# A change to a kernel

A Trainium2 kernel in raw Bass. Each change is traced through the code before it is run; then its result is given, and at the end why.

## The kernel

This version passes the check below. Parts that the changes do not touch are left out, as marked.

~~~python
from contextlib import ExitStack
import concourse.bass as bass
from concourse import mybir
ALU = mybir.AluOpType
ACT = mybir.ActivationFunctionType
AX = mybir.AxisListType
F32 = mybir.dt.float32
BF16 = mybir.dt.bfloat16
I32 = mybir.dt.int32
P = 128
N = 6250
E = 100000
D = 128
NBLK = -(-N // P)
# ... lines 15 to 17 left out
BASES = 4
# ... lines 19 to 45 left out
    def sb(name, shape, dt=F32):
        return ctx.enter_context(nc.sbuf_tensor(f"{phase}_{name}", shape, dt))
    def ps(name, shape, dt=F32):
        return ctx.enter_context(nc.psum_tensor(f"{phase}_{name}", shape, dt))
    def sem(name):
        semaphore = nc.alloc_semaphore(f"{phase}_{name}")
        k.semaphores.append(semaphore)
        return semaphore
    return sb, ps, sem
def load_blocks(nc, engine, chunk, count):
    _, regs = nc.values_load_multi_w_load_instructions(
        chunk, engines=[engine], min_val=0, max_val=NBLK - 1,
        skip_runtime_bounds_check_because="the table is clamped to the last block")
    return regs
def mark(nc, onehots, count, number):
    chunks, width = onehots.shape[1], onehots.shape[2]
# ... lines 62 to 70 left out
        sb, ps, sem = tools(nc, k, ctx, "const")
        pool_step = sem("pool_step")
        made = sem("made")
        block = ctx.enter_context(nc.Block())
# ... lines 75 to 87 left out
        def _(dve):
            dve.wait_ge(made, 1)
            nc.vector.tensor_copy(k.identb[:], k.ident[:])
            nc.vector.tensor_copy(k.countb[:], k.count[:])
def load_edges(nc, k, key, fields, rec, keys, prepare):
    with ExitStack() as ctx:
        sb, ps, sem = tools(nc, k, ctx, prepare)
        raw = sb("raw", [P, len(fields) + 1, EC], I32)
        hi = sb("hi", [P, EC], I32)
        lo = sb("lo", [P, EC], I32)
        padded = sem("padded")
        loaded = sem("loaded")
        step = sem("step")
        rest = E - EMAIN * P
        block = ctx.enter_context(nc.Block())
        @block.sync
        def _(sp):
            sp.wait_ge(padded, 1)
            for n, field in enumerate([key, *fields]):
                tile = raw[:, n, :] if field.dtype == I32 else raw[:, n, :].bitcast(F32)
                sp.dma_start(tile[:, 0:EMAIN],
                             field[0:EMAIN * P].rearrange("(p c) -> p c", p=P)).then_inc(loaded, 16)
                sp.dma_start(tile[0:rest, EMAIN:EMAIN + 1],
                             field[EMAIN * P:E].rearrange("(p c) -> p c", c=1)).then_inc(loaded, 16)
# ... lines 112 to 129 left out
        sb, ps, sem = tools(nc, k, ctx, name)
# ... lines 131 to 133 left out
        block = ctx.enter_context(nc.Block())
        @block.vector
        def _(dve):
            nc.vector.memset(pad[:, :, 0:1], -1.0)
            nc.vector.memset(pad[:, :, 1:4], 0.0).then_inc(filled, 1)
        @block.sync
        def _(sp):
            sp.wait_ge(filled, 1)
            for table in tables:
                sp.dma_start(table[LEAD:LEAD + NSLOT, :].rearrange("(p c) f -> p (c f)", p=P),
                             pad[:].rearrange("p c f -> p (c f)")).then_inc(stored, 16)
                sp.dma_start(table[0:LEAD, :], pad[0:1, 0, :]).then_inc(stored, 16)
            sp.wait_ge(stored, 32 * len(tables))
def histogram(nc, k, keys, counts, name):
    with ExitStack() as ctx:
        sb, ps, sem = tools(nc, k, ctx, name)
        batch = 2 * G
        steps = EC // batch // 2
# ... lines 152 to 154 left out
        total = ps("total", [HIS, P])
# ... lines 156 to 158 left out
        block = ctx.enter_context(nc.Block())
# ... lines 160 to 184 left out
        sb, ps, sem = tools(nc, k, ctx, name)
# ... lines 186 to 197 left out
        turned = ps("turned", [P, P])
# ... lines 199 to 203 left out
        block = ctx.enter_context(nc.Block())
        @block.gpsimd
        def _(pool):
            nc.gpsimd.iota(chunk_no[:], [[1, CH]], base=0, channel_multiplier=0,
                           allow_small_or_imprecise_dtypes=True).then_inc(numbered, 1)
# ... lines 209 to 249 left out
        sb, ps, sem = tools(nc, k, ctx, name)
# ... lines 251 to 261 left out
        turned = ps("turned", [HIS, 2, 2 * G, P], BF16)
# ... lines 263 to 266 left out
        turned_ok = sem("turned_ok")
# ... lines 268 to 277 left out
        block = ctx.enter_context(nc.Block())
# ... lines 279 to 376 left out
        sb, ps, sem = tools(nc, k, ctx, name)
# ... lines 378 to 383 left out
        turned = ps("turned", [P, 8, 512])
        loaded = sem("loaded")
        found = sem("found")
        flagged = sem("flagged")
        turned_ok = sem("turned_ok")
        done = sem("done")
        stored = sem("stored")
        block = ctx.enter_context(nc.Block())
# ... lines 392 to 394 left out
        def _(sp):
            sp.dma_start(lst[:], chunk_major(LEAD)).then_inc(loaded, 16)
            sp.dma_start(prev[:], chunk_major(LEAD - 1)).then_inc(loaded, 16)
            sp.wait_ge(flagged, 2)
            sp.dma_start(breaks[0:NSLOT].rearrange("(q p e) -> p q e", q=QT, e=P), breaks_sb[:]).then_inc(stored, 16)
            sp.dma_start(breaks[NSLOT:NSLOT + P].rearrange("(a b) -> a b", a=1), end[:]).then_inc(stored, 16)
            sp.wait_ge(stored, 32)
# ... lines 402 to 442 left out
        sb, ps, sem = tools(nc, k, ctx, name)
        total = sb("total", [P, NBLK, D])
# ... lines 445 to 456 left out
        block = ctx.enter_context(nc.Block())
        @block.scalar
        def _(act):
            with act.Fori(0, ROUNDS) as i:
                for s in range(SLOTS):
                    act.wait_ge(summed, i * SLOTS + s + 1)
                    nc.scalar.copy(ring[:, s, :], o.other[:, bass.ds((i * SLOTS + s) * G, G)]).then_inc(listed, 1)
        @block.gpsimd
        def _(pool):
            with pool.Fori(0, ROUNDS) as i:
                for s in range(SLOTS):
                    pool.wait_ge(listed, i * SLOTS + s + 1)
                    pool.sem_inc(running, 1)
                    for g in range(G):
                        nc.gpsimd.indirect_dma_start(rows[:, s, g, :], None, table_in,
                                                     bass.IndirectOffsetOnAxis(ap=ring[:, s, g:g + 1], axis=0),
                                                     ).then_inc(got[s], 16)
# ... lines 474 to 511 left out
        def _(sp):
            sp.wait_ge(added, GROUPS * G + 2 * G)
            sp.dma_start(table_out.rearrange("(b p) f -> p b f", p=P), total[:]).then_inc(stored, 16)
            sp.wait_ge(stored, 16)
def segment_maximum(nc, k, o, breaks, heads, scores, minus, keep, name):
    strips = P // heads
    width = CH // strips
    length = width * P
    with ExitStack() as ctx:
        sb, ps, sem = tools(nc, k, ctx, name)
# ... lines 522 to 524 left out
        piece = sb("piece", [P, 2, P])
        column = sb("column", [P, 4])
        row = sb("row", [1, 2, P])
# ... lines 528 to 530 left out
        turned = ps("turned", [P, 2, 512])
        small = ps("small", [P, 2, 512])
        back = ps("back", [P, 2, 512])
        loaded = sem("loaded")
        copied = sem("copied")
        turned_ok = sem("turned_ok")
# ... lines 537 to 541 left out
        used = sem("used")
# ... lines 543 to 545 left out
        block = ctx.enter_context(nc.Block())
        @block.sync
        def _(sp):
            for s in range(strips):
                sp.dma_start(brk[s * heads:(s + 1) * heads, :],
                             breaks[s * length:(s + 1) * length + 1].rearrange("(a l) -> a l", a=1)
                             .to_broadcast([heads, length + 1])).then_inc(loaded, 16)
# ... lines 553 to 649 left out
NBD = NBLK + NBLK % 2
# ... lines 651 to 654 left out
        sb, ps, sem = tools(nc, k, ctx, name)
# ... lines 656 to 660 left out
        turned = ps("turned", [P, 2, 2 * G, P], BF16)
        own = ps("own", [P, 2, G, D])
# ... lines 663 to 668 left out
        turned_ok = sem("turned_ok")
        copied = sem("copied")
# ... lines 671 to 674 left out
        steps = 3 if extra else 1
        block = ctx.enter_context(nc.Block())
# ... lines 677 to 797 left out
        sb, ps, sem = tools(nc, k, ctx, name)
        raised = sem("raised")
        block = ctx.enter_context(nc.Block())
        @block.scalar
        def _(act):
            for t in tensors:
                nc.scalar.activation(t[:], t[:], ACT.Exp).then_inc(raised, 1)
        @block.vector
        def _(dve):
            if begins is not None:
                dve.wait_ge(raised, len(tensors))
                t = tensors[-1]
                nc.vector.tensor_tensor(t[:], t[:], begins[:, 0:CH].rearrange("p (c a) -> p c a", a=1)
                                        .to_broadcast([P, CH, t[:].shape[2]]), ALU.mult)
def sum_pass(nc, k, o, store, weights, extras, total, name):
    extra_w = sum(t[:].shape[2] for t in extras)
    width = extra_w + (D if store is not None else 0)
    with ExitStack() as ctx:
        sb, ps, sem = tools(nc, k, ctx, name)
# ... lines 817 to 821 left out
        loaded = [sem(f"loaded{s}") for s in range(SLOTS)]
# ... lines 823 to 827 left out
        block = ctx.enter_context(nc.Block())
        if store is not None:
            @block.sync
            def _(sp):
                with sp.Fori(0, ROUNDS) as i:
                    for s in range(SLOTS):
                        sp.wait_ge(weighed, i * SLOTS + s + 1)
                        sp.dma_start(values[:, s, :], store[bass.ds(i * SLOTS + s, 1), :, :]
                                     .rearrange("a p f -> p (a f)")).then_inc(loaded[s], 16)
# ... lines 837 to 904 left out
def weigh_and_sum(nc, k, o, index, table, spread, total, name):
    heads = 8
    row = 2 * D + heads
    with ExitStack() as ctx:
        sb, ps, sem = tools(nc, k, ctx, name)
# ... lines 910 to 918 left out
        turned = ps("turned", [P, 2, 2 * G, P], BF16)
        own = ps("own", [P, 2, G, D])
# ... lines 921 to 925 left out
        turned_ok = sem("turned_ok")
        copied = sem("copied")
# ... lines 928 to 935 left out
        block = ctx.enter_context(nc.Block())
# ... lines 937 to 1006 left out
        def _(dve):
            def hot(n, b):
                mark(nc, onehot[:, b, :, :], k.count, o.place[:, bass.ds(n * G, G)]).then_inc(hot_ok, 1)
            def add(n, b, blocks, g):
                dve.wait_ge(added, n * G + g + 2 * G)
                here = total[:, bass.ds(blocks[g], 1), :]
# ... lines 1013 to 1017 left out
            def a_round(i, first):
                for s in range(SLOTS):
# ... lines 1020 to 1043 left out
                    nc.vector.tensor_tensor(score[:, b, :, :], score[:, b, :, :], rows[:, s, :, 2 * D:row],
                                            ALU.subtract).then_inc(d, 1)
# ... lines 1046 to 1053 left out
                    nc.vector.tensor_tensor(
# ... lines 1055 to 1057 left out
                        .to_broadcast([P, G, heads, D // heads]), ALU.mult).then_inc(weighed, 1)
# ... lines 1059 to 1061 left out
                blocks = load_blocks(nc, dve.engine, o.block[:, n * G:(n + 1) * G], G)
                for g in range(G):
                    add(n, n % 2, blocks, g)
HEADS1, HEADS2, HEADS3 = 8, 4, 8
# ... lines 1066 to 1071 stand in the diff
        count[0] += 1
# ... lines 1073 to 1078 stand in the diff
        w = sb("w", [P, len(pairs), D])
        turned = ps("turned", [P, 512])
        loaded = sem("loaded")
        turned_ok = sem("turned_ok")
        block = ctx.enter_context(nc.Block())
        @block.sync
        def _(sp):
            for n, (_, source) in enumerate(pairs):
                sp.dma_start(w[:, n, :], source).then_inc(loaded, 16)
        @block.tensor
        def _(pe):
            pe.wait_ge(loaded, 16 * len(pairs))
            for n in range(len(pairs)):
                last = nc.tensor.transpose(turned[:, n * D:(n + 1) * D], w[:, n, :], k.ident[:])
            last.then_inc(turned_ok, 1)
        @block.vector
        def _(dve):
            dve.wait_ge(turned_ok, 1)
            for n, (out, _) in enumerate(pairs):
                nc.vector.tensor_copy(out, turned[:, n * D:(n + 1) * D])
def load_all(nc, k, pairs, name):
    with ExitStack() as ctx:
        sb, ps, sem = tools(nc, k, ctx, name)
        loaded = sem("loaded")
        block = ctx.enter_context(nc.Block())
        @block.sync
        def _(sp):
            for out, source in pairs:
                sp.dma_start(out, source).then_inc(loaded, 16)
            sp.wait_ge(loaded, 16 * len(pairs))
def row_on_all(vector):
    return vector.rearrange("(a f) -> a f", a=1).to_broadcast([P, vector.shape[0]])
def split_parts(nc, k, source, spread, at, name):
# ... lines 1112 to 1127 stand in the diff
        square = sb("square", [P, 2, PIECE, D])
        mean = sb("mean", [P, NBD])
        var = sb("var", [P, NBD])
        root = sb("root", [P, NBD])
        scale = sb("scale", [P, NBD])
# ... lines 1133 to 1136 left out
        step = sem("step")
        scaled = sem("scaled")
        stored = sem("stored")
        block = ctx.enter_context(nc.Block())
        spread = lambda t, n: t[:, n * PIECE:(n + 1) * PIECE].rearrange("p (b a) -> p b a", a=1).to_broadcast([P, PIECE, D])
        @block.vector
        def _(dve):
            chain = in_steps(dve, step)
            dve.sem_inc(summed, 2)
            for n in range(PIECES):
                here = x[:, n * PIECE:(n + 1) * PIECE, :]
# ... lines 1148 to 1150 left out
                nc.vector.tensor_tensor(here, here, spread(mean, n), ALU.subtract).then_inc(centred, 1)
# ... lines 1152 to 1155 left out
            dve.wait_ge(summed, PIECES + 2)
# ... lines 1157 to 1159 left out
            for n in range(PIECES):
                here = x[:, n * PIECE:(n + 1) * PIECE, :]
                nc.vector.tensor_tensor(here, here, spread(scale, n), ALU.mult).then_inc(scaled, 1)
        @block.scalar
        def _(act):
            for n in range(PIECES):
                act.wait_ge(centred, n + 1)
                act.wait_ge(summed, n + 1)
                nc.scalar.activation(square[:, n % 2, :, :], x[:, n * PIECE:(n + 1) * PIECE, :],
                                     ACT.Square).then_inc(squared, 1)
            act.wait_ge(step, 2 * PIECES + 1)
            nc.scalar.activation(root[:], var[:], ACT.Sqrt).then_inc(deviated, 1)
        if out is not None:
            @block.sync
            def _(sp):
                full = NBLK - 1
                sp.wait_ge(scaled, PIECES)
                sp.dma_start(out[0:full * P, :].rearrange("(b p) f -> p b f", p=P), x[:, 0:full, :]).then_inc(stored, 16)
                sp.dma_start(out[full * P:N, :], x[0:TAIL, full, :]).then_inc(stored, 16)
                sp.wait_ge(stored, 32)
def polynomial(nc, k, hops, weights, name):
# ... lines 1181 to 1190 stand in the diff
        turned_ok = sem("turned_ok")
        copied = sem("copied")
        mixed = sem("mixed")
        added = sem("added")
        block = ctx.enter_context(nc.Block())
# ... lines 1196 to 1246 stand in the diff
        sb, ps, sem = tools(nc, k, ctx, name)
        kind_i = sb("kind_i", [P, NBD], I32)
        kind = sb("kind", [P, NBD])
        comp = sb("comp", [P, TYPES, 4 * BASES])
        is_type = sb("is_type", [P, 2, NBD])
        part = sb("part", [P, 2, NBD, 4 * BASES])
        step = sem("step")
        padded = sem("padded")
        loaded = sem("loaded")
        full = NBLK - 1
        block = ctx.enter_context(nc.Block())
        @block.sync
        def _(sp):
            for n, c in enumerate(comps):
                sp.dma_start(comp[:, :, n * BASES:(n + 1) * BASES],
                             c.rearrange("(a t) b -> a t b", a=1).to_broadcast([P, TYPES, BASES])).then_inc(loaded, 16)
# ... lines 1263 to 1268 left out
        def _(dve):
            chain = in_steps(dve, step)
# ... lines 1271 to 1281 left out
def relation_weights(nc, k, att, msg, pri, att_sb, msg_sb, name):
    head = D // HEADS1
    with ExitStack() as ctx:
        sb, ps, sem = tools(nc, k, ctx, name)
        priority = sb("priority", [P, TYPES * HEADS1])
        cleared = sem("cleared")
        loaded = sem("loaded")
        block = ctx.enter_context(nc.Block())
        @block.vector
        def _(dve):
            nc.vector.memset(att_sb[:], 0.0)
            nc.vector.memset(msg_sb[:], 0.0).then_inc(cleared, 1)
            dve.wait_ge(loaded, 16 * (2 * HEADS1 + 1))
            a = att_sb[:].rearrange("p t (h j) -> p (t h) j", h=HEADS1)
            nc.vector.scalar_tensor_tensor(out=a, in0=a, scalar=float(head) ** -0.5,
                                           in1=priority[:].rearrange("p (t a) -> p t a", a=1)
                                           .to_broadcast([P, TYPES * HEADS1, head]), op0=ALU.mult, op1=ALU.mult)
        @block.sync
        def _(sp):
            sp.dma_start(priority[:], row_on_all(pri.rearrange("t h -> (t h)"))).then_inc(loaded, 16)
            sp.wait_ge(cleared, 1)
            for source, out in ((att, att_sb), (msg, msg_sb)):
# ... lines 1304 to 1311 stand in the diff
    step(2, 0, None)
    with engine.Fori(0, (NBD - 4) // 2) as i:
        step(i * 2 + 3, 1, i * 16 + 16)
        step(i * 2 + 4, 0, i * 16 + 16)
    step(NBD - 1, 1, 16 * (NBD // 2 - 1))
def relation_tables(nc, k, bases, att_sb, msg_sb, mix, queries, table, name):
    with ExitStack() as ctx:
        sb, ps, sem = tools(nc, k, ctx, name)
        w = sb("w", [P, 3, BASES * D])
        x = sb("x", [P, 2, D])
        xt = sb("xt", [P, 2, P])
        scaled = sb("scaled", [P, 4, D])
# ... lines 1324 to 1326 left out
        turned = ps("turned", [P, 4, P])
        based = ps("based", [P, 3, BASES, D])
        related = ps("related", [P, 4, 4, D])
        loaded = sem("loaded")
        own = sem("own")
        turned_x = sem("turned_x")
        xt_ok = sem("xt_ok")
        based_ok = sem("based_ok")
        mixed = sem("mixed")
# ... lines 1336 to 1339 left out
        left = sem("left")
        right = sem("right")
        stored = [sem("stored0"), sem("stored1")]
        block = ctx.enter_context(nc.Block())
# ... lines 1344 to 1359 left out
        def _(act):
            def own_rows(n, b):
                act.wait_ge(turned_x, n + 1)
                nc.scalar.copy(x[:, b, :], k.x[:, bass.ds(n, 1), :]).then_inc(own, 1)
            def take_turned(n, b):
                act.wait_ge(turned_x, n + 3)
                nc.scalar.copy(xt[:, b, :], turned[:, 0, :]).then_inc(xt_ok, 1)
# ... lines 1367 to 1384 left out
        def _(pe):
# ... lines 1386 to 1394 left out
            def step(n, b, saved):
# ... lines 1396 to 1413 left out
                for j in range(2):
                    turn = nc.tensor.transpose(turned[:, 2 + j, :], kv[:, j, :], k.ident[:])
# ... lines 1416 to 1421 left out
            pe.wait_ge(left, NBD - 1)
# ... lines 1423 to 1425 left out
        def _(dve):
# ... lines 1427 to 1431 left out
            def step(n, b, saved):
                for basis in range(BASES):
                    for j, out in enumerate((queries[:, bass.ds(n, 1), :], kv[:, 0:1, :], kv[:, 1:2, :])):
                        part = based[:, j:j + 1, basis, :]
                        by = mix[:, bass.ds(n, 1), j * BASES + basis:j * BASES + basis + 1].rearrange("p a b -> p (a b)")
                        if basis == 0:
                            dve.wait_ge(based_ok, n * 3 + 1 + j)
                            if j > 0 and not at(n, 0):
                                dve.wait_ge(turned_kv, n)
                            made = nc.vector.tensor_scalar(out, part, by, None, ALU.mult)
                        else:
                            dve.wait_ge(d, n * 12 + (basis - 1) * 3 + j + 1)
                            made = nc.vector.scalar_tensor_tensor(out=out, in0=part, scalar=by, in1=out,
                                                                  op0=ALU.mult, op1=ALU.add)
                        made.then_inc(d, 1)
                dve.wait_ge(d, n * 12 + 12)
                dve.sem_inc(mixed, 1)
                if not at(n, 0):
                    take_rows(n - 1, 1 - b, saved)
# ... lines 1451 to 1466 stand in the diff
        step = sem("step")
        own = sem("own")
# ... lines 1469 to 1474 stand in the diff
        @block.sync
        def _(sp):
            sp.dma_start(w[:].rearrange("p (b o) -> p b o", b=BASES), base.rearrange("b (i o) -> i b o", o=D)).then_inc(loaded, 16)
            sp.dma_start(wl[:], loop_w).then_inc(loaded, 16)
# ... lines 1479 to 1513 stand in the diff
            den = total[:, 0:NBLK, D:D + HEADS1]
            chain(nc.vector.tensor_single_scalar(den, den, TINY, ALU.max))
# ... lines 1516 to 1601 stand in the diff
        sb, ps, sem = tools(nc, k, ctx, name)
        pair = sb("pair", [P, PIECE, D])
        step = sem("step")
        block = ctx.enter_context(nc.Block())
        @block.vector
        def _(dve):
            chain = in_steps(dve, step)
            for n in range(PIECES):
                here = slice(n * PIECE, (n + 1) * PIECE)
                flat = pair[:].rearrange("p b f -> p (b f)")
                chain(nc.vector.tensor_tensor(pair[:], left[:, here, :], right[:, here, :], ALU.add))
                chain(nc.vector.scalar_tensor_tensor(out=flat, in0=flat, scalar=0.2, in1=flat, op0=ALU.mult, op1=ALU.max))
# ... lines 1614 to 1618 left out
def attention_output(nc, k, total, left_table, bias, name):
    with ExitStack() as ctx:
        sb, ps, sem = tools(nc, k, ctx, name)
        left = sb("left", [P, NBLK, D])
        bias_row = sb("bias_row", [P, D])
        den = sb("den", [P, NBLK, HEADS2])
        alone = sb("alone", [P, NBLK, HEADS2])
        loaded = sem("loaded")
        step = sem("step")
        block = ctx.enter_context(nc.Block())
        head = D // HEADS2
        @block.sync
        def _(sp):
            sp.dma_start(left[:], left_table[0:NP, :].rearrange("(b p) f -> p b f", p=P)).then_inc(loaded, 16)
            sp.dma_start(bias_row[:], row_on_all(bias)).then_inc(loaded, 16)
        @block.vector
        def _(dve):
            chain = in_steps(dve, step)
# ... lines 1637 to 1654 left out
def value_rows(nc, k, total, values, table, name):
    with ExitStack() as ctx:
        sb, ps, sem = tools(nc, k, ctx, name)
        rows = sb("rows", [P, NBLK, D + HEADS3])
        rden = sb("rden", [P, NBLK, HEADS3])
        step = sem("step")
        made = sem("made")
        stored = sem("stored")
        block = ctx.enter_context(nc.Block())
        head = D // HEADS3
        @block.vector
        def _(dve):
            chain = in_steps(dve, step)
# ... lines 1668 to 1675 left out
        def _(sp):
            sp.wait_ge(made, HEADS3)
            sp.dma_start(table[0:NP, D:2 * D + HEADS3].rearrange("(b p) f -> p b f", p=P), rows[:]).then_inc(stored, 16)
            sp.wait_ge(stored, 16)
def load_nodes(nc, k, x, hops, name):
    with ExitStack() as ctx:
        sb, ps, sem = tools(nc, k, ctx, name)
        cleared = sem("cleared")
        loaded = sem("loaded")
        full = NBLK - 1
        block = ctx.enter_context(nc.Block())
        @block.vector
        def _(dve):
            nc.vector.memset(k.x[:], 0.0).then_inc(cleared, 1)
        @block.sync
        def _(sp):
            sp.wait_ge(cleared, 1)
            sp.dma_start(k.x[:, 0:full, :], x[0:full * P, :].rearrange("(b p) f -> p b f", p=P)).then_inc(loaded, 16)
            sp.dma_start(k.x[0:TAIL, full, :], x[full * P:N, :]).then_inc(loaded, 16)
            for h in range(3):
                sp.dma_start(hops[h][NP:NPD, :].rearrange("(b p) f -> p b f", p=P),
                             k.x[:, NBLK:NBD, :]).then_inc(loaded, 16)
            sp.wait_ge(loaded, 80)
def typed_rows(nc, k, o, name):
    with ExitStack() as ctx:
        sb, ps, sem = tools(nc, k, ctx, name)
        block = ctx.enter_context(nc.Block())
        @block.vector
        def _(dve):
            nc.vector.scalar_tensor_tensor(out=o.typed[:], in0=o.typed[:], scalar=float(NPD), in1=o.other[:],
                                           op0=ALU.mult, op1=ALU.add)
def graph_network(nc, a, out):
    k = Shared()
    k.semaphores = []
    with ExitStack() as ctx:
        def sb(name, shape, dt=F32):
            return ctx.enter_context(nc.sbuf_tensor(f"k_{name}", shape, dt))
        def dram(name, shape, dt=F32):
            return nc.dram_tensor(name, shape, dt, kind="Internal").ap()
        k.ident = sb("ident", [P, P])
        k.identb = sb("identb", [P, P], BF16)
        k.before = sb("before", [P, P])
        k.count = sb("count", [P, P])
# ... lines 1719 to 1721 left out
        mix = sb("mix", [P, NBD, 4 * BASES])
# ... lines 1723 to 1732 left out
        hops = [dram(f"hops{h}", [NPD, D]) for h in range(3)]
# ... lines 1734 to 1743 left out
        for o, n, key, fields in ((by_src, "src", a["src"], [a["dst"], a["edge_weight"]]),
                                  (by_dst, "dst", a["dst"], [a["src"], a["edge_type_8"]])):
            with ExitStack() as sort:
                def tmp(name, shape, dt=F32):
                    return sort.enter_context(nc.sbuf_tensor(f"{n}_sort_{name}", shape, dt))
                o.block_base = tmp("block_base", [P, CH])
                with ExitStack() as early:
                    def tmp2(name, shape, dt=F32):
                        return early.enter_context(nc.sbuf_tensor(f"{n}_sort_{name}", shape, dt))
# ... lines 1753 to 1771 left out
        with ExitStack() as layer:
            scores = layer.enter_context(nc.sbuf_tensor("l1_scores", [P, CH, HEADS1], F32))
            with ExitStack() as first:
                spread = first.enter_context(nc.sbuf_tensor("l1_spread", [P, NBD, 3, D], BF16))
                with ExitStack() as dense:
                    def tmp(name, shape, dt=F32):
                        return dense.enter_context(nc.sbuf_tensor(f"l1_{name}", shape, dt))
# ... lines 1779 to 1797 left out
        with ExitStack() as layer:
            scores = layer.enter_context(nc.sbuf_tensor("l2_scores", [P, CH, HEADS2], F32))
            loops = layer.enter_context(nc.sbuf_tensor("l2_loops", [P, CH, HEADS2], F32))
            with ExitStack() as first:
                def tmp(name, shape, dt=F32):
                    return first.enter_context(nc.sbuf_tensor(f"l2_{name}", shape, dt))
# ... lines 1804 to 1888 left out
    for name, value in inputs.items():
# ... lines 1890 to 1897 left out
~~~

## The check

Each version is built for the chip and then run in the instruction-level simulator with its race detector on. The run must end, and the outputs must be finite and agree with the reference within bounds. A version can fail by a data race, a semaphore race, a deadlock, NaN or inf, wrong values, a read of memory that it has not written, or a refusal by the build. The simulator fills memory that was never written with NaN and refuses most reads of bytes that still belong to an earlier tile. The race detector takes semaphore waits and drains, with what follows from them, as order. Queue order serves between TensorE's matmuls and transposes, except in the row-tile case below; on another engine it does not order a compute instruction's write after an earlier compute instruction's read, whatever the distance. It also counts as data races, when nothing orders them, two engines on one PSUM bank and 32-partition quadrant, reads included; two matmuls from different row tiles of one tiling mode into one bank and quadrant; and two Pool instructions in which different Q7 cores both read or both write the same 16 partitions, the cores being counted from each operand's start partition. A wait on an engine's compute instruction covers its earlier compute instructions. Most reads of SBUF or PSUM bytes last written under another tensor's name are refused, padding included.

## Change 1, to the kernel above

~~~diff
--- before.py
+++ after.py
@@ -1066,6 +1066,9 @@
 PIECE = 10
 PIECES = NBD // PIECE
 assert PIECES * PIECE == NBD
+BATCH = 5
+BATCHES = NBD // BATCH
+assert BATCHES * BATCH == NBD and BATCHES % 2 == 0
 def in_steps(engine, step):
     count = [0]
     def take(instruction):
@@ -1073,6 +1076,8 @@
         instruction.then_inc(step, 1)
         engine.wait_ge(step, count[0])
     return take
+def at(n, value):
+    return isinstance(n, int) and n == value
 def turn_weights(nc, k, pairs, name):
     with ExitStack() as ctx:
         sb, ps, sem = tools(nc, k, ctx, name)
@@ -1112,16 +1117,27 @@
     width = source.shape[2]
     with ExitStack() as ctx:
         sb, ps, sem = tools(nc, k, ctx, name)
-        step = sem("step")
-        block = ctx.enter_context(nc.Block())
-        @block.vector
-        def _(dve):
-            chain = in_steps(dve, step)
-            for part in range(3):
-                out = spread[:, :, part, at:at + width]
-                chain(nc.vector.tensor_copy(out, source))
-                if part < 2:
-                    chain(nc.vector.tensor_tensor(source, source, out, ALU.subtract))
+        rounded = sem("rounded")
+        left = sem("left")
+        pieces = [slice(n * PIECE, (n + 1) * PIECE) for n in range(PIECES)]
+        block = ctx.enter_context(nc.Block())
+        @block.scalar
+        def _(act):
+            for part in range(2):
+                for n, piece in enumerate(pieces):
+                    if part > 0:
+                        act.wait_ge(left, n + 1)
+                    nc.scalar.copy(spread[:, piece, part, at:at + width], source[:, piece, :]).then_inc(rounded, 1)
+        @block.vector
+        def _(dve):
+            for part in range(2):
+                for n, piece in enumerate(pieces):
+                    dve.wait_ge(rounded, part * PIECES + n + 1)
+                    nc.vector.tensor_tensor(source[:, piece, :], source[:, piece, :],
+                                            spread[:, piece, part, at:at + width], ALU.subtract).then_inc(left, 1)
+            for n, piece in enumerate(pieces):
+                dve.wait_ge(left, PIECES + n + 1)
+                nc.vector.tensor_copy(spread[:, piece, 2, at:at + width], source[:, piece, :])
 def layernorm(nc, k, x, out, name):
     with ExitStack() as ctx:
         sb, ps, sem = tools(nc, k, ctx, name)
@@ -1181,10 +1197,10 @@
     with ExitStack() as ctx:
         sb, ps, sem = tools(nc, k, ctx, name)
         w = sb("w", [P, 4, D])
-        z = sb("z", [P, 2, 4, D])
+        z = sb("z", [P, 2, 4, BATCH, D])
         zt = sb("zt", [P, 2, 4, P])
         turned = ps("turned", [P, 2, 4, P])
-        y = ps("y", [P, 2, 512])
+        y = ps("y", [P, 2, 1024])
         loaded_w = sem("loaded_w")
         loaded = [sem("loaded0"), sem("loaded1")]
         own = sem("own")
@@ -1196,51 +1212,67 @@
         @block.sync
         def _(sp):
             sp.dma_start(w[:], weights.rearrange("t p f -> p t f")).then_inc(loaded_w, 16)
-            with sp.Fori(0, NBD // 2) as i:
+            with sp.Fori(0, BATCHES // 2) as i:
                 for b in range(2):
                     n = i * 2 + b
-                    sp.wait_ge(turned_ok, n + 1)
+                    sp.wait_ge(turned_ok, n * BATCH + BATCH)
                     for h in range(3):
-                        sp.dma_start(z[:, b, 1 + h, :], hops[h][bass.ds(n * P, P), :]).then_inc(loaded[b], 16)
+                        sp.dma_start(z[:, b, 1 + h, :, :], hops[h][bass.ds(n * BATCH * P, BATCH * P), :]
+                                     .rearrange("(j p) f -> p j f", p=P)).then_inc(loaded[b], 16)
         @block.scalar
         def _(act):
-            act.sem_inc(copied, 1)
-            with act.Fori(0, NBD // 2) as i:
+            act.sem_inc(copied, 2)
+            with act.Fori(0, BATCHES // 2) as i:
                 for b in range(2):
                     n = i * 2 + b
-                    act.wait_ge(turned_ok, n + 1)
-                    nc.scalar.copy(z[:, b, 0, :], k.x[:, bass.ds(n, 1), :]).then_inc(own, 1)
-                    act.wait_ge(turned_ok, n + 3)
-                    act.wait_ge(mixed, n + 1)
-                    nc.scalar.copy(zt[:, b, :, :], turned[:, b, :, :]).then_inc(copied, 1)
+                    act.wait_ge(turned_ok, n * BATCH + BATCH)
+                    nc.scalar.copy(z[:, b, 0, :, :], k.x[:, bass.ds(n * BATCH, BATCH), :]).then_inc(own, 1)
+                    for j in range(BATCH):
+                        c = (b * BATCH + j) % 2
+                        act.wait_ge(turned_ok, n * BATCH + j + 2 * BATCH + 1)
+                        act.wait_ge(mixed, n * BATCH + j + 1)
+                        nc.scalar.copy(zt[:, c, :, :], turned[:, c, :, :]).then_inc(copied, 1)
         @block.tensor
         def _(pe):
-            pe.sem_inc(turned_ok, 2)
+            def turn(n, m, b, j):
+                if j == 0:
+                    pe.wait_ge(own, n + 1)
+                c = (b * BATCH + j) % 2
+                pe.wait_ge(copied, m + 1)
+                for t in range(4):
+                    last = nc.tensor.transpose(turned[:, c, t, :], z[:, b, t, j, :], k.ident[:])
+                last.then_inc(turned_ok, 1)
+            def multiply(m, b, j):
+                c = (b * BATCH + j) % 2
+                pe.wait_ge(copied, m + 3)
+                for t in range(4):
+                    last = nc.tensor.matmul(y[:, b, j * D:(j + 1) * D], zt[:, c, t, :], w[:, t, :], start=(t == 0),
+                                            stop=(t == 3))
+                last.then_inc(mixed, 1)
+            pe.sem_inc(turned_ok, 2 * BATCH)
             pe.sem_inc(mixed, 2)
             pe.wait_ge(loaded_w, 16)
-            with pe.Fori(0, NBD // 2) as i:
+            with pe.Fori(0, BATCHES // 2) as i:
                 for b in range(2):
                     n = i * 2 + b
+                    m = n * BATCH
                     pe.wait_ge(loaded[b], i * 48 + 48)
-                    pe.wait_ge(own, n + 1)
-                    pe.wait_ge(copied, n + 1)
-                    for t in range(4):
-                        last = nc.tensor.transpose(turned[:, b, t, :], z[:, b, t, :], k.ident[:])
-                    last.then_inc(turned_ok, 1)
-                    pe.wait_ge(copied, n + 2)
                     pe.wait_ge(added, n + 1)
-                    for t in range(4):
-                        last = nc.tensor.matmul(y[:, b, 0:D], zt[:, b, t, :], w[:, t, :], start=(t == 0), stop=(t == 3))
-                    last.then_inc(mixed, 1)
+                    turn(n, m, b, 0)
+                    for j in range(1, BATCH):
+                        turn(n, m + j, b, j)
+                        multiply(m + (j - 1), b, j - 1)
+                    multiply(m + (BATCH - 1), b, BATCH - 1)
         @block.vector
         def _(dve):
             dve.sem_inc(added, 2)
-            with dve.Fori(0, NBD // 2) as i:
+            with dve.Fori(0, BATCHES // 2) as i:
                 for b in range(2):
                     n = i * 2 + b
-                    dve.wait_ge(mixed, n + 3)
-                    here = k.x[:, bass.ds(n, 1), :]
-                    nc.vector.scalar_tensor_tensor(out=here, in0=y[:, b:b + 1, 0:D], scalar=float(D) ** -0.5, in1=here,
+                    dve.wait_ge(mixed, n * BATCH + BATCH + 2)
+                    here = k.x[:, bass.ds(n * BATCH, BATCH), :]
+                    nc.vector.scalar_tensor_tensor(out=here, in0=y[:, b, 0:BATCH * D].rearrange("p (j f) -> p j f", j=BATCH),
+                                                   scalar=float(D) ** -0.5, in1=here,
                                                    op0=ALU.mult, op1=ALU.add).then_inc(added, 1)
 def type_weights(nc, k, node_type, comps, mix, name):
     with ExitStack() as ctx:
@@ -1304,8 +1336,6 @@
                 for h in range(HEADS1):
                     sp.dma_start(out[h * head:(h + 1) * head, :, h * head:(h + 1) * head],
                                  source[:, h, :, :].rearrange("t i j -> i t j")).then_inc(loaded, 16)
-def at(n, value):
-    return isinstance(n, int) and n == value
 def in_blocks(engine, step):
     step(0, 0, None)
     step(1, 1, None)
@@ -1451,16 +1481,18 @@
             in_blocks(dve, step)
             take_rows(NBD - 1, 1, 16 * (NBD // 2 - 1))
 def relation_output(nc, k, total, base, loop_w, bias, mix, name):
+    pairs = NBD // 2
     with ExitStack() as ctx:
         sb, ps, sem = tools(nc, k, ctx, name)
         w = sb("w", [P, BASES * D])
         wl = sb("wl", [P, D])
         bias_row = sb("bias_row", [P, D])
-        inputs = sb("inputs", [P, 2, 2, D])
-        turned_sb = sb("turned_sb", [P, 2, 2, P])
-        mixed = sb("mixed", [P, 2, D])
+        inputs = sb("inputs", [P, 2, 2, 2, D])
+        by = sb("by", [P, 2, 2, BASES])
+        turned_sb = sb("turned_sb", [P, 2, 4, P])
+        mixed = sb("mixed", [P, 2, 2, D])
         turned = ps("turned", [P, 2, 4, P])
-        based = ps("based", [P, 2, BASES, D])
+        based = ps("based", [P, 2, 2, BASES, D])
         looped = ps("looped", [P, 2, 512])
         loaded = sem("loaded")
         normed = sem("normed")
@@ -1469,6 +1501,7 @@
         turned_ok = sem("turned_ok")
         copied = sem("copied")
         based_ok = sem("based_ok")
+        weights = sem("weights")
         d = sem("d")
         done = sem("done")
         block = ctx.enter_context(nc.Block())
@@ -1479,35 +1512,51 @@
             sp.dma_start(bias_row[:], row_on_all(bias)).then_inc(loaded, 16)
         @block.scalar
         def _(act):
-            act.wait_ge(normed, NBLK)
-            act.sem_inc(copied, 1)
-            with act.Fori(0, NBD // 2) as i:
-                for b in range(2):
-                    n = i * 2 + b
-                    act.wait_ge(turned_ok, n + 1)
-                    nc.scalar.copy(inputs[:, b, 0, :], total[:, bass.ds(n, 1), 0:D])
-                    nc.scalar.copy(inputs[:, b, 1, :], k.x[:, bass.ds(n, 1), :]).then_inc(own, 1)
-                    act.wait_ge(turned_ok, n + 3)
-                    act.wait_ge(based_ok, n + 1)
-                    nc.scalar.copy(turned_sb[:, b, :, :], turned[:, b, 0:2, :]).then_inc(copied, 1)
+            def own_rows(n, b):
+                act.wait_ge(normed, n * 2 + 2)
+                act.wait_ge(turned_ok, n + 1)
+                nc.scalar.copy(inputs[:, b, 0, :, :], total[:, bass.ds(n * 2, 2), 0:D])
+                nc.scalar.copy(inputs[:, b, 1, :, :], k.x[:, bass.ds(n * 2, 2), :]).then_inc(own, 1)
+            def a_pair(n, b, last=False):
+                if not last:
+                    own_rows(n + 1, 1 - b)
+                act.wait_ge(turned_ok, n + 3)
+                act.wait_ge(based_ok, n + 1)
+                nc.scalar.copy(turned_sb[:, b, :, :], turned[:, b, :, :]).then_inc(copied, 1)
+                act.wait_ge(done, n + 1)
+                nc.scalar.copy(by[:, b, :, :], mix[:, bass.ds(n * 2, 2), 3 * BASES:4 * BASES]).then_inc(weights, 1)
+            act.sem_inc(copied, 2)
+            own_rows(0, 0)
+            with act.Fori(0, pairs // 2) as i:
+                a_pair(i * 2, 0)
+                a_pair(i * 2 + 1, 1)
+            a_pair(pairs - 1, 0, True)
         @block.tensor
         def _(pe):
+            def turn(n, b):
+                pe.wait_ge(own, n + 1)
+                pe.wait_ge(copied, n + 1)
+                for j in range(4):
+                    last = nc.tensor.transpose(turned[:, b, j, :], inputs[:, b, j // 2, j % 2, :], k.ident[:])
+                last.then_inc(turned_ok, 1)
+            def a_pair(n, b, last=False):
+                if not last:
+                    turn(n + 1, 1 - b)
+                pe.wait_ge(copied, n + 3)
+                pe.wait_ge(done, n + 1)
+                for j in range(2):
+                    nc.tensor.matmul(based[:, b, j, :, :], turned_sb[:, b, j, :], w[:], start=True, stop=True)
+                    product = nc.tensor.matmul(looped[:, b, j * D:(j + 1) * D], turned_sb[:, b, 2 + j, :], wl[:],
+                                               start=True, stop=True)
+                product.then_inc(based_ok, 1)
             pe.sem_inc(turned_ok, 2)
             pe.sem_inc(based_ok, 2)
             pe.wait_ge(loaded, 48)
-            with pe.Fori(0, NBD // 2) as i:
-                for b in range(2):
-                    n = i * 2 + b
-                    pe.wait_ge(own, n + 1)
-                    pe.wait_ge(copied, n + 1)
-                    for j in range(2):
-                        last = nc.tensor.transpose(turned[:, b, j, :], inputs[:, b, j, :], k.ident[:])
-                    last.then_inc(turned_ok, 1)
-                    pe.wait_ge(copied, n + 2)
-                    pe.wait_ge(done, n + 1)
-                    nc.tensor.matmul(based[:, b, :, :], turned_sb[:, b, 0, :], w[:], start=True, stop=True)
-                    nc.tensor.matmul(looped[:, b, 0:D], turned_sb[:, b, 1, :], wl[:], start=True,
-                                     stop=True).then_inc(based_ok, 1)
+            turn(0, 0)
+            with pe.Fori(0, pairs // 2) as i:
+                a_pair(i * 2, 0)
+                a_pair(i * 2 + 1, 1)
+            a_pair(pairs - 1, 0, True)
         @block.vector
         def _(dve):
             chain = in_steps(dve, step)
@@ -1516,86 +1565,128 @@
             chain(nc.vector.reciprocal(den, den))
             for n in range(NBLK):
                 part = total[:, n, 0:D].rearrange("p (h f) -> p h f", h=HEADS1)
-                by = total[:, n, D:D + HEADS1].rearrange("p (h a) -> p h a", a=1).to_broadcast([P, HEADS1, D // HEADS1])
-                nc.vector.tensor_tensor(part, part, by, ALU.mult).then_inc(normed, 1)
+                over = total[:, n, D:D + HEADS1].rearrange("p (h a) -> p h a", a=1).to_broadcast([P, HEADS1, D // HEADS1])
+                nc.vector.tensor_tensor(part, part, over, ALU.mult).then_inc(normed, 1)
+            dve.sem_inc(normed, NBD - NBLK)
             dve.sem_inc(done, 2)
             dve.wait_ge(loaded, 48)
-            with dve.Fori(0, NBD // 2) as i:
-                for b in range(2):
-                    n = i * 2 + b
-                    m = mixed[:, b, :]
-                    dve.wait_ge(based_ok, n + 3)
-                    dve.wait_ge(done, n + 1)
-                    nc.vector.tensor_tensor(m, looped[:, b, 0:D], bias_row[:], ALU.add).then_inc(d, 1)
-                    for basis in range(BASES):
-                        dve.wait_ge(d, n * 5 + basis + 1)
-                        by = mix[:, bass.ds(n, 1), 3 * BASES + basis:3 * BASES + basis + 1].rearrange("p a b -> p (a b)")
-                        nc.vector.scalar_tensor_tensor(out=m, in0=based[:, b, basis, :], scalar=by, in1=m, op0=ALU.mult,
-                                                       op1=ALU.add).then_inc(d, 1)
-                    dve.wait_ge(d, n * 5 + 5)
-                    here = k.x[:, bass.ds(n, 1), :]
-                    nc.vector.scalar_tensor_tensor(out=here, in0=mixed[:, b:b + 1, :], scalar=0.0, in1=here, op0=ALU.max,
-                                                   op1=ALU.add).then_inc(done, 1)
+            steps = 1 + 2 * BASES
+            def a_pair(n, b):
+                m = mixed[:, b, :, :]
+                dve.wait_ge(based_ok, n + 3)
+                dve.wait_ge(weights, n + 1)
+                dve.wait_ge(done, n + 1)
+                nc.vector.tensor_tensor(m, looped[:, b, 0:2 * D].rearrange("p (j f) -> p j f", j=2),
+                                        bias_row[:].rearrange("p (a f) -> p a f", a=1).to_broadcast([P, 2, D]),
+                                        ALU.add).then_inc(d, 1)
+                for basis in range(BASES):
+                    for j in range(2):
+                        if basis > 0 or j == 0:
+                            dve.wait_ge(d, n * steps + max(1, 2 * basis + j))
+                        nc.vector.scalar_tensor_tensor(out=mixed[:, b, j, :], in0=based[:, b, j, basis, :],
+                                                       scalar=by[:, b, j, basis:basis + 1], in1=mixed[:, b, j, :],
+                                                       op0=ALU.mult, op1=ALU.add).then_inc(d, 1)
+                dve.wait_ge(d, n * steps + steps)
+                here = k.x[:, bass.ds(n * 2, 2), :]
+                nc.vector.scalar_tensor_tensor(out=here, in0=m, scalar=0.0, in1=here, op0=ALU.max,
+                                               op1=ALU.add).then_inc(done, 1)
+            with dve.Fori(0, pairs // 2) as i:
+                a_pair(i * 2, 0)
+                a_pair(i * 2 + 1, 1)
+            a_pair(pairs - 1, 0)
 def project(nc, k, source, w, bias, outputs, name):
     width = w.shape[1]
     with ExitStack() as ctx:
         sb, ps, sem = tools(nc, k, ctx, name)
-        x = sb("x", [P, 2, D])
-        xt = sb("xt", [P, 2, P])
-        y = sb("y", [P, 2, width]) if bias is not None else None
-        turned = ps("turned", [P, 2, 512])
-        product = ps("product", [P, 2, 512])
+        x = sb("x", [P, 2, BATCH, D])
+        xt = sb("xt", [P, 2, BATCH, P])
+        y = sb("y", [P, 2, BATCH, width]) if any(add for *_, add in outputs) else None
+        turned = ps("turned", [P, 1024])
+        product = ps("product", [P, 2, -(-BATCH * width // 512) * 512])
         own = sem("own")
         turned_ok = sem("turned_ok")
         copied = sem("copied")
         made = sem("made")
+        scaled = sem("scaled")
         d = sem("d")
         used = sem("used")
         block = ctx.enter_context(nc.Block())
         @block.scalar
         def _(act):
-            act.sem_inc(copied, 1)
-            with act.Fori(0, NBD // 2) as i:
+            def own_rows(n, b):
+                act.wait_ge(turned_ok, n + 1)
+                nc.scalar.copy(x[:, b, :, :], source[:, bass.ds(n * BATCH, BATCH), :]).then_inc(own, 1)
+            def take_turned(n, b):
+                act.wait_ge(turned_ok, n + 3)
+                act.wait_ge(made, n + 1)
+                nc.scalar.copy(xt[:, b, :, :].rearrange("p j f -> p (j f)"), turned[:, 0:BATCH * P]).then_inc(copied, 1)
+            own_rows(0, 0)
+            with act.Fori(0, BATCHES // 2 - 1) as i:
                 for b in range(2):
-                    n = i * 2 + b
-                    act.wait_ge(turned_ok, n + 1)
-                    nc.scalar.copy(x[:, b, :], source[:, bass.ds(n, 1), :]).then_inc(own, 1)
-                    act.wait_ge(turned_ok, n + 3)
-                    act.wait_ge(made, n + 1)
-                    nc.scalar.copy(xt[:, b, :], turned[:, b, 0:P]).then_inc(copied, 1)
+                    own_rows(i * 2 + b + 1, 1 - b)
+                    take_turned(i * 2 + b, b)
+            own_rows(BATCHES - 1, 1)
+            take_turned(BATCHES - 2, 0)
+            take_turned(BATCHES - 1, 1)
         @block.tensor
         def _(pe):
+            def turn(n, b):
+                pe.wait_ge(own, n + 1)
+                if not at(n, 0):
+                    pe.wait_ge(copied, n)
+                for j in range(BATCH):
+                    last = nc.tensor.transpose(turned[:, j * P:(j + 1) * P], x[:, b, j, :], k.ident[:])
+                last.then_inc(turned_ok, 1)
+            def multiply(n, b):
+                pe.wait_ge(copied, n + 1)
+                pe.wait_ge(used, n + 1)
+                for j in range(BATCH):
+                    last = nc.tensor.matmul(product[:, b, j * width:(j + 1) * width], xt[:, b, j, :], w, start=True,
+                                            stop=True)
+                last.then_inc(made, 1)
             pe.sem_inc(turned_ok, 2)
             pe.sem_inc(made, 2)
-            with pe.Fori(0, NBD // 2) as i:
+            turn(0, 0)
+            with pe.Fori(0, BATCHES // 2 - 1) as i:
                 for b in range(2):
-                    n = i * 2 + b
-                    pe.wait_ge(own, n + 1)
-                    pe.wait_ge(copied, n + 1)
-                    nc.tensor.transpose(turned[:, b, 0:P], x[:, b, :], k.ident[:]).then_inc(turned_ok, 1)
-                    pe.wait_ge(copied, n + 2)
-                    pe.wait_ge(used, n + 1)
-                    nc.tensor.matmul(product[:, b, 0:width], xt[:, b, :], w, start=True, stop=True).then_inc(made, 1)
-        @block.vector
-        def _(dve):
+                    turn(i * 2 + b + 1, 1 - b)
+                    multiply(i * 2 + b, b)
+            turn(BATCHES - 1, 1)
+            multiply(BATCHES - 2, 0)
+            multiply(BATCHES - 1, 1)
+        @block.vector
+        def _(dve):
+            count = 0
+            if bias is not None:
+                for lo, hi, scale, _, _ in outputs:
+                    if scale != 1.0:
+                        count += 1
+                        nc.vector.tensor_scalar(bias[:, lo:hi], bias[:, lo:hi], scale, None, ALU.mult).then_inc(scaled, 1)
+                if count:
+                    dve.wait_ge(scaled, count)
             dve.sem_inc(used, 2)
-            with dve.Fori(0, NBD // 2) as i:
+            with dve.Fori(0, BATCHES // 2) as i:
                 for b in range(2):
                     n = i * 2 + b
                     dve.wait_ge(made, n + 3)
                     dve.wait_ge(used, n + 1)
-                    src = product[:, b:b + 1, 0:width]
-                    if bias is not None:
-                        nc.vector.tensor_tensor(y[:, b, :], product[:, b, 0:width], bias, ALU.add).then_inc(d, 1)
-                        dve.wait_ge(d, n + 1)
-                        src = y[:, b:b + 1, :]
+                    whole = product[:, b, 0:BATCH * width].rearrange("p (j f) -> p j f", j=BATCH)
                     for lo, hi, scale, out, add in outputs:
-                        here = out[:, bass.ds(n, 1), :]
+                        here = out[:, bass.ds(n * BATCH, BATCH), :]
+                        src = whole[:, :, lo:hi]
+                        if bias is None:
+                            last = nc.vector.tensor_copy(here, src)
+                            continue
+                        row = bias[:, lo:hi].rearrange("p (a f) -> p a f", a=1).to_broadcast([P, BATCH, hi - lo])
                         if add:
-                            last = nc.vector.scalar_tensor_tensor(out=here, in0=src[:, :, lo:hi], scalar=scale, in1=here,
+                            nc.vector.tensor_tensor(y[:, b, :, :], src, row, ALU.add).then_inc(d, 1)
+                            dve.wait_ge(d, n + 1)
+                            last = nc.vector.tensor_tensor(here, here, y[:, b, :, :], ALU.add)
+                        elif scale != 1.0:
+                            last = nc.vector.scalar_tensor_tensor(out=here, in0=src, scalar=scale, in1=row,
                                                                   op0=ALU.mult, op1=ALU.add)
                         else:
-                            last = nc.vector.tensor_scalar(here, src[:, :, lo:hi], scale, None, ALU.mult)
+                            last = nc.vector.tensor_tensor(here, src, row, ALU.add)
                     last.then_inc(used, 1)
 def self_scores(nc, k, left, right, att_row, scores, name):
     with ExitStack() as ctx:
~~~

### Trace

1. The hunks in order, with N=6250, NBLK=49, NBD=50, PIECES=5, BATCH=5, BATCHES=10, pairs=25.
   - Constants: `BATCH`, `BATCHES`; both asserts hold. `at` moves up.
   - `split_parts`: the rounding of parts 0 and 1 moves to ScalarE, subtraction stays on VectorE; semaphores `rounded`, `left`.
   - `polynomial`: `z` becomes `[P, 2, 4, BATCH, D]`, `y` `[P, 2, 1024]`; `copied` starts at 2, `turned_ok` at 10.
   - `relation_output`: pairs of blocks; new `by`, `weights`; `based` doubles; `normed` waited for gradually, with `dve.sem_inc(normed, NBD - NBLK)`.
   - `project`: batches of five; `turned` `[P, 1024]`, larger `product`; bias scaled first; `scaled`.

2. `split_parts`. Its parameter `at` hides the function only locally. Part 0, piece 0: ScalarE copies and `rounded`=1; VectorE waits for 1, then subtracts in place. Part 1 on ScalarE waits `left` n+1, so it reads the remainder. VectorE waits 5+n+1 on `rounded`; last piece, 10. The final copy waits `left` 5+n+1, up to 10. Can the in-place write overtake ScalarE's read? The `rounded` wait orders it.

3. `polynomial` banks. `turned` takes 2 banks and `y` 4, so 6 of 8. For j=0..3 the output lies at columns 0..511 and for j=4 at 512..639, so no matmul crosses a bank. Does `start=(t == 0)` of j=1 spoil j=0? Group j=0 has all four matmuls issued before it, and clearing bits leaves data alone, as the Trainium skill's PSUM page states.

4. `polynomial` semaphores. With m = 10i+5b+j, parity is (5b+j)%2, as the code has it. `turn` waits `copied` m+1; from 2 that means copies 0..m-2, the last user of that bank. `multiply` waits m+3, copy m itself. ScalarE waits `turned_ok` m+11, transpose m from 10, and `mixed` m+1, products through m-2, which frees `zt[:, c]`. `z[:, b]` is refilled at `turned_ok` 5n+5: 5n-5 transposes, batches through n-2. `loaded[b]` at i*48+48 needs all three DMAs of each trip, and the next trip's DMAs are issued only after the transposes behind that wait. VectorE waits `mixed` 5n+7, all products of batch n. At n=0: 7; at n=9: 52, the final total. `added` n+1 frees `y[:, b]`. Could the pipeline lock? Turn m needs copy m-2, copy m needs product m-2, and product m-1 needs copy m-1; each points backward.

5. `relation_output` PSUM: `turned` 2 banks, `based` 2·2·4·128·4 = 8192 bytes, 4 banks, `looped` 2 banks. That is exactly 8. Each `based[:, b, j, :, :]` is one bank, and the two `looped` groups are single matmuls on disjoint columns.

6. `relation_output` pairs. `own_rows(n)` waits `turned_ok` n+1, so turn n-2 has released `inputs[:, b]`. The copy to `turned_sb` waits turn n and products through n-2. `by` is rewritten at `done` n+1, after VectorE's pair n-2, and read behind `weights` n+1. The loop covers n=0..23, with `own_rows(24, 0)` issued in pair 23, and the tail does 24. In `d`, the addition is 9n+1, then (basis, j) is 9n+2+2·basis+j. Step (1,0) waits 9n+2, step (1,1) waits 9n+3, and the end waits 9n+9: each covers its predecessor in the same half.

7. The new waits on `normed`. ScalarE: `act.wait_ge(normed, n * 2 + 2)`, then reads `total[:, bass.ds(n * 2, 2), 0:D]`. VectorE: 49 multiplications each `.then_inc(normed, 1)`, then `dve.sem_inc(normed, NBD - NBLK)`, an increment of 1, with no wait between. Is that increment ordered after the 49th multiplication finishes? The Trainium skill's PSUM page says that a sequencer-only increment waits only for earlier instructions to be dispatched, not completed, and is not a completion signal. VectorE's queue is 8 deep, so several multiplications may be outstanding when it fires.

8. Middle values for that. Suppose 45 multiplications (rows 0..44) are complete and the rest are queued. The lone increment makes `normed` 46. Pair n=22 waits for 46 and reads rows 44 and 45, yet row 45 may still be in progress. So the wait for 46 can be met by multiplication 45's increment or by the extra one. The same holds in principle for the other n below 24; only the final wait for 50 needs every increment. The code elsewhere puts `dve.wait_ge(d, n * 12 + 12)` before `dve.sem_inc(mixed, 1)`. Nothing like it stands here: the three `chain` waits precede the multiplications.

9. Does pacing close it? The removed line was `act.wait_ge(normed, NBLK)`, with no extra increment, so all 49 had to complete. Now ScalarE runs alongside the multiplications, and no edge makes VectorE's extra increment follow ScalarE's earlier waits. VectorE's later waits on `based_ok` come after the increment. The other initial increments (`done`, `copied`, `turned_ok`, `based_ok`) precede every completion increment on their semaphore, so they do not share this trouble.

10. `project`. `turn(n)` waits `copied` n, all earlier copies, matching the single `turned`. ScalarE copies 640 columns at `turned_ok` n+3 and `made` n+1. The loop has 4 trips, n=0..7, then turn 9 and products 8 and 9; ScalarE's tail matches. Transpose j=4 starts at column 512, the next bank. For width 128, `product` takes 4 banks, 6 in all; for 256, 6 banks, 8 in all, with outputs at multiples of 256. A width of 384 would not fit, but the callers are left out. Scaled bias plus scaled product equals the former scaled sum; the branch with `add` ignores `scale`, harmless at 1.0, and callers are not printed. SBUF totals cannot be formed.

11. Weighing: buffers, banks and the three pipelines close. One fault stands: the sequencer increment on `normed` can meet waits meant for the multiplications, which also leaves `total` unprotected in the last pairs before 24. The forecast is a semaphore race reported on `normed`. The remaining doubt is whether the checker takes VectorE's plain increment as following its earlier multiplications; if it does, the version would probably pass.

Verdict before the run: it fails with a semaphore race (chance of passing: 36 in 100).

### Result

The version failed with a semaphore race.

~~~text
SemaphoreRace: DVE (I-7413) increments semaphore 155:l1_out_normed from 49 to 50 and is not ordered after Activation (I-7207)'s wait for it >= 2, which can be met by DVE (I-7364) (incremented it to 1), DVE (I-7365) (incremented it to 2) and also by DVE (I-7364) (incremented it to 1) and this update: on hardware the wait may pass after either.
~~~

## Trying a fix

Step 7 found it. DVE I-7413 is `dve.sem_inc(normed, NBD - NBLK)`, 49 to 50; I-7364 and I-7365 are the first two multiplications, and Activation I-7207 is pair 0's wait for 2. The increment must follow all 49 completions.

~~~diff
--- before.py
+++ after.py
@@ -1568,4 +1568,5 @@
                 over = total[:, n, D:D + HEADS1].rearrange("p (h a) -> p h a", a=1).to_broadcast([P, HEADS1, D // HEADS1])
                 nc.vector.tensor_tensor(part, part, over, ALU.mult).then_inc(normed, 1)
+            dve.wait_ge(normed, NBLK)
             dve.sem_inc(normed, NBD - NBLK)
             dve.sem_inc(done, 2)
~~~

VectorE now waits for 49, which only its 49 multiplications can supply, so the extra increment follows every increment that the waits for 2 to 48 count. The wait for 50 still gets its last count. No deadlock arises, since the multiplications need nothing from ScalarE, and no memory is added. The remaining risk is a hidden fault in the paired loop or in `project`, whose callers are not printed; their counts close as traced. Chance of passing: 85 in 100.

The patched version passed the check.

The pass confirms that the lone increment was the only fault the check found; the patched version was not run on a chip. The patch cures it: `dve.wait_ge(normed, NBLK)` puts the increment behind all 49 completions. ScalarE may still start pairs while multiplications run, so the change keeps its aim. What is given up is VectorE running on past its own outstanding multiplications.

## Why change 1 failed

A wait for at least a count tolerates an increment that it did not count, but that could meet it in place of one that it counted, only if that increment is ordered after the wait, or after the increments that the wait counted. The lone increment was neither. Before the change `act.wait_ge(normed, NBLK)` needed all 49 completions, and nothing else raised `normed`.

The Trainium skill's PSUM page gives the reason: a sequencer-only increment waits only for dispatch. Whether a chip would read an unfinished row is another matter, and it was not run. In ScalarE's `a_pair(2)` the line `act.wait_ge(done, n + 1)` waits for 3, which needs VectorE's pair 0 and so all 49 multiplications. Only the waits in `own_rows` for pairs 0 to 3, for counts 2 to 8, can pass before that. For the lone increment to meet one of them wrongly, at least 42 multiplications would have to be outstanding when it fires, and VectorE's queue is 8 deep. The reported race is therefore one of order: nothing in the program orders the increment, and only the queue's depth would keep a chip from reading too early. The patch supplies that order.

The trace in hindsight. The forecast before the first run was right, and step 7 decided it. Step 8 is false in "the three `chain` waits precede the multiplications": there are two, on `tensor_single_scalar` and `reciprocal`; the finding stands. Step 8 is also false in its example: ScalarE reaches pair 22's wait for 46 only after `done` has reached 21, which needs VectorE's pair 18, so all 49 multiplications are complete and row 45 is finished. The same `done` waits make its claim for "the other n below 24" false from n=4 on, and step 11 false in saying that `total` is unprotected in the last pairs before 24. Step 9 asked whether pacing closes the gap and missed these waits; they do not order the lone increment after the early waits, such as the reported one for 2. The result settles step 11's doubt: the checker does not take the plain increment as following the earlier multiplications. Step 10 leaves the widths passed to `project` and the SBUF totals open because the callers are left out; the patched version, which leaves `project` alone, passed.

To carry over. When one full wait is replaced by waits for intermediate counts, check, for each of those waits, every increment that it does not count but that could meet it in place of one that it counts: it has to be ordered after that wait, or after the increments that the wait counts. A trailing stand-alone increment that pads the total can meet an earlier wait in place of a completion.
